# A change to a kernel

A Trainium2 kernel in raw Bass. Each change is traced through the code before it is run; then its result is given, and at the end why.

## The kernel

This version passes the check below. Parts that the changes do not touch are left out, as marked.

~~~python
from contextlib import ExitStack
import concourse.bass as bass
from concourse import mybir
F32 = mybir.dt.float32
BF16 = mybir.dt.bfloat16
I32 = mybir.dt.int32
ALU = mybir.AluOpType
ACT = mybir.ActivationFunctionType
P = 128
BANK = 512
def build_graph_layers(nc, x, src, dst, edge_attr, edge_weight, W_lin, b_lin, W_edge, b_edge,
                       W1, b1, W2, b2, out):
    N, D = x.shape
    E, DE = edge_attr.shape
    T = -(-N // P)
    NP = T * P
    NR = N - (T - 1) * P
    C = -(-E // P)
    ER = E - (C - 1) * P
    K = 4
    PL = C // K
    LROW = K * P
    LR = E - (PL - 1) * LROW
    DX = DE + 2
    NB = -(-NP // BANK)
    EPS = 1e-5
    assert C % K == 0 and PL <= P and D == P and DX <= P
    TC = T + 1
    REC = DE + 8
    STG = 2
    NSTG = 4
    UNIT = STG * NSTG
    UNITS = C // UNIT
    assert C % UNIT == 0 and T % 2 == 1
    table = nc.dram_tensor("node_table", [NP, D], F32, kind="Internal").ap()
    records = nc.dram_tensor("records", [T * P * TC, REC], F32, kind="Internal").ap()
    wmat = nc.dram_tensor("wmat", [NP, NP], F32, kind="Internal").ap()
    with ExitStack() as ctx:
        def sb(name, shape, dt=F32):
            return ctx.enter_context(nc.sbuf_tensor(name, shape, dt))
        def sem(name):
            return ctx.enter_context(nc.semaphore(name))
        def psum(name, shape, dt=F32):
            return ctx.enter_context(nc.psum_tensor(name, shape, dt))
        x_sb = sb("x_sb", [P, T, D])
        z_sb = sb("z_sb", [P, T, D])
# ... lines 47 to 57 left out
        oh_dst = arena_b[:, T * C:2 * T * C]
        rec = sb("rec", [P, 2, TC, REC])
        stage = sb("stage", [P, NSTG, STG, REC])
        metaX = sb("metaX", [P, C, 8])
        metaP = sb("metaP", [P, 3, C])
        edge_acc = sb("edge_acc", [P, T, DX])
        last_row = sb("last_row", [P, D])
        ohd = sb("ohd", [P, 4, P], BF16)
        ohs = sb("ohs", [P, 4, P])
        ohw = sb("ohw", [P, 4, 3, P], BF16)
        hslot = sb("hslot", [P, 4, D])
        iotaF = sb("iotaF", [P, P])
        iotaB = sb("iotaB", [P, P], BF16)
        iotaD = sb("iotaD", [P, P], BF16)
        pcol = sb("pcol", [P, 1])
        ident = sb("ident", [P, P])
        identB = sb("identB", [P, P], BF16)
# ... lines 75 to 78 left out
        ones_col = sb("ones_col", [P, 1])
        listI = sb("listI", [P, 2, LROW + 1], I32)
        listF = sb("listF", [P, 3, LROW])
        ti = sb("ti", [P, 3, C], I32)
        tf = sb("tf", [P, 6, C])
        shiB = sb("shiB", [P, C], BF16)
        tb = sb("tb", [P, C], BF16)
        cumB = sb("cumB", [T, C], BF16)
        before = sb("before", [P, C])
        bad = sb("bad", [P, 4])
        cnt = sb("cnt", [P, 5 * T])
        flagI = sb("flagI", [1, 1], I32)
        slotF = sb("slotF", [P, 2, 3])
        slotI = sb("slotI", [P, 2, 1], I32)
        erow = sb("erow", [P, 2, DX])
# ... lines 94 to 110 left out
        acc = psum("acc", [P, 8 * BANK])
        work = [acc[:, (6 + q) * BANK:(7 + q) * BANK] for q in range(2)]
        x_in = sem("x_in")
# ... lines 114 to 116 left out
        pool_consts = sem("pool_consts")
        consts = sem("consts")
# ... lines 119 to 122 left out
        hi_ready = sem("hi_ready")
        oh_src_ready = sem("oh_src_ready")
        oh_dst_ready = sem("oh_dst_ready")
# ... lines 126 to 130 left out
        pairs_copied = sem("pairs_copied")
        count_done = sem("count_done")
        bad_ready = sem("bad_ready")
        bad_done = sem("bad_done")
        flag_ready = sem("flag_ready")
        ln_var = sem("ln_var")
        ln_std = sem("ln_std")
        z_ready = sem("z_ready")
        table_out = sem("table_out")
        gen_consts = sem("gen_consts")
# ... lines 141 to 148 left out
        scattered = [sem(f"scattered{k}") for k in range(NSTG)]
        rec_in = [sem(f"rec_in{k}") for k in range(2)]
        ohd_ready = sem("ohd_ready")
        ohw_ready = sem("ohw_ready")
        built = sem("built")
        evac = sem("evac")
        diag_taken = sem("diag_taken")
        edge_added = sem("edge_added")
# ... lines 157 to 174 left out
        dve_chain = sem("dve_chain")
        pool_turn = sem("pool_turn")
        HALF = C // 2
        banks = [(b * BANK, min(NP, (b + 1) * BANK)) for b in range(NB)]
        block = ctx.enter_context(nc.Block())
        def sorted_fits(eng):
            eng.wait_ge(flag_ready, 1)
            return eng.value_load(flagI[0:1, 0:1], min_val=0, max_val=1)
        def build_tiles(eng, body):
            for par in range(2):
                body(0, par)
            with eng.Fori(1, T // 2) as tt:
                for par in range(2):
                    body(tt, par)
            body(T // 2, 0)
        @block.sync
        def _(sp):
# ... lines 192 to 209 left out
            sp.dma_start(w2[:, :], W2).then_inc(weights_in, 16)
            sp.dma_start(we[0:DE, :], W_edge).then_inc(weights_in, 16)
            sp.dma_start(we[DE:DE + 1, :], b_lin.rearrange("(a d) -> a d", a=1)).then_inc(weights_in, 16)
            sp.dma_start(be[DE:DE + 1, :], b_edge.rearrange("(a d) -> a d", a=1)).then_inc(weights_in, 16)
            sp.dma_start(b1s[:, :], b1.rearrange("(a d) -> a d", a=1).broadcast_to([P, D])).then_inc(weights_in, 16)
            sp.dma_start(b2s[:, :], b2.rearrange("(a d) -> a d", a=1).broadcast_to([P, D])).then_inc(weights_in, 16)
            fast = sorted_fits(sp)
            with sp.If(fast):
                def stage_load(unit, k, last=False):
                    row = unit * (UNIT * P) + k * (STG * P)
                    if last:
                        at = (C - STG) * P
                        sp.dma_start(stage[:, k, 0, 0:DE], edge_attr[at:at + P, :]).then_inc(stage_in[k], 16)
                        sp.dma_start(stage[0:ER, k, 1, 0:DE], edge_attr[at + P:E, :]).then_inc(stage_in[k], 16)
                    else:
                        sp.dma_start(stage[:, k, :, 0:DE],
                                     edge_attr[bass.ds(row, STG * P), :].rearrange("(c p) f -> p c f", p=P)).then_inc(stage_in[k], 16)
                    sp.dma_start(stage[:, k, :, DE:REC],
                                 metaX[:, bass.ds(unit * UNIT + k * STG, STG), :]).then_inc(stage_in[k], 16)
                for k in range(NSTG):
                    stage_load(0, k)
                with sp.Fori(0, UNITS - 2) as n:
                    for k in range(NSTG):
                        sp.wait_ge(scattered[k], n * (16 * STG) + 16 * STG)
                        stage_load(n + 1, k)
                for k in range(NSTG):
                    sp.wait_ge(scattered[k], (UNITS - 1) * 16 * STG)
                    stage_load(UNITS - 1, k, last=(k == NSTG - 1))
                for k in range(NSTG):
                    sp.wait_ge(scattered[k], UNITS * 16 * STG)
                for t in range(2):
                    sp.dma_start(rec[:, t, :, :], records[t * P * TC:(t + 1) * P * TC, :]
                                 .rearrange("(p j) r -> p j r", p=P)).then_inc(rec_in[t], 16)
                with sp.Fori(1, T // 2) as tt:
                    for par in range(2):
                        sp.wait_ge(built, tt * (2 * TC) + ((par - 1) * TC + 4))
                        sp.dma_start(rec[:, par, :, :], records[bass.ds(tt * (2 * P * TC) + par * P * TC, P * TC), :]
                                     .rearrange("(p j) r -> p j r", p=P)).then_inc(rec_in[par], 16)
                sp.wait_ge(built, (T - 2) * TC + 4)
                sp.dma_start(rec[:, 0, :, :], records[(T - 1) * P * TC:T * P * TC, :]
                             .rearrange("(p j) r -> p j r", p=P)).then_inc(rec_in[0], 16)
                sp.wait_ge(w_stored, 1)
                sp.wait_ge(sum_done, 1)
                for r in range(2):
                    if r:
                        sp.wait_ge(w_used, T + 4)
                    with sp.Fori(0, T // 4) as q:
                        for k in range(4):
                            sp.wait_ge(w_used, q * 4 + (k + 1 + r * T))
                            sp.dma_start(wslot[:, k, :], wmat[bass.ds(q * (4 * P) + k * P, P), :]).then_inc(w_in[k], 16)
                    sp.wait_ge(w_used, (r + 1) * T)
                    sp.dma_start(wslot[:, 0, :], wmat[(T - 1) * P:T * P, :]).then_inc(w_in[0], 16)
            with sp.Else():
                sp.wait_ge(zeros_out, 16 * T)
                with sp.Fori(0, HALF - 1) as i:
                    for k in range(2):
                        sp.wait_ge(chunk_done, 2 * i + k + 1)
                        sp.dma_start(erow[:, k, 0:DE], edge_attr[bass.ds(i * (2 * P) + k * P, P), :]).then_inc(erow_in[k], 16)
                sp.wait_ge(chunk_done, C - 1)
                sp.dma_start(erow[:, 0, 0:DE], edge_attr[(C - 2) * P:(C - 1) * P, :]).then_inc(erow_in[0], 16)
                sp.wait_ge(chunk_done, C)
                sp.dma_start(erow[0:ER, 1, 0:DE], edge_attr[(C - 1) * P:E, :]).then_inc(erow_in[1], 16)
                for r in range(3):
                    sp.wait_ge(z_ready, r + 1)
                    if r:
                        sp.wait_ge(sum_done, r + 1)
                    sp.dma_start(table.rearrange("(t p) f -> p t f", p=P), z_sb[:, :, :]).then_inc(table_out, 16)
                    sp.wait_ge(table_out, 16 * (r + 1))
            sp.wait_ge(out_ready, 1)
            sp.dma_start(out[0:(T - 1) * P, :].rearrange("(t p) f -> p t f", p=P), z_sb[:, 0:T - 1, :]).then_inc(out_done, 16)
            sp.dma_start(out[(T - 1) * P:N, :], z_sb[0:NR, T - 1, :]).then_inc(out_done, 16)
            sp.wait_ge(out_done, 32)
        @block.gpsimd
        def _(pool):
            pool.memset(listI[:, 0, :], -1).then_inc(pads_set, 1)
            pool.memset(listI[:, 1, :], N - 1).then_inc(pads_set, 1)
            pool.memset(listF[:, 2, :], 0.0).then_inc(pads_set, 1)
            pool.iota(iotaF[:, :], [[1, P]], base=0, channel_multiplier=0,
                      allow_small_or_imprecise_dtypes=True).then_inc(pool_consts, 1)
            pool.iota(pcol[:, :], [[0, 1]], base=0, channel_multiplier=1,
                      allow_small_or_imprecise_dtypes=True).then_inc(pool_consts, 1)
            pool.memset(rec[:, 0, :, :], 0.0).then_inc(pads_set, 1)
            pool.memset(x_sb[:, T - 1, :], 0.0).then_inc(pads_set, 1)
            pool.memset(we[:, :], 0.0).then_inc(pads_set, 1)
            pool.memset(zeros[:, :], 0.0).then_inc(pool_consts, 1)
            pool.memset(ones_col[:, :], 1.0).then_inc(pool_consts, 1)
            pool.memset(metaX[:, :, 0:1], 1.0).then_inc(pool_consts, 1)
            pool.memset(edge_acc[:, :, :], 0.0).then_inc(pool_consts, 1)
            pool.wait_ge(hi_ready, 2)
            for t in range(T):
                last = pool.tensor_scalar(oh_dst.rearrange("p (c t) -> p c t", t=T)[:, :, t], tf[:, 1, :], float(t), None,
                                          ALU.is_equal)
            last.then_inc(oh_dst_ready, 1)
            fast = sorted_fits(pool)
            with pool.If(fast):
                pool.wait_ge(zeros_out, 16 * T)
                def scatter(k, c, n=P):
                    pool.indirect_dma_start(
                        out=records[:, :], out_offset=bass.IndirectOffsetOnAxis(
                            ap=stage[0:n, k, c, REC - 1:REC].bitcast(I32), axis=0),
                        in_=stage[0:n, k, c, :], in_offset=None).then_inc(scattered[k], 16)
                with pool.Fori(0, UNITS - 1) as n:
                    for k in range(NSTG):
# ... lines 313 to 316 left out
                for k in range(NSTG):
                    pool.wait_ge(stage_in[k], UNITS * 32 + (16 if k == NSTG - 1 else 0))
                    for c in range(STG):
                        scatter(k, c, ER if k == NSTG - 1 and c == STG - 1 else P)
            with pool.Else():
                pool.iota(iota_n, [[1, NP]], base=0, channel_multiplier=0,
                          allow_small_or_imprecise_dtypes=True).then_inc(gen_consts, 1)
                pool.memset(erow[:, :, :], 1.0).then_inc(gen_consts, 1)
                for r in range(3):
                    pool.wait_ge(table_out, 16 * (r + 1))
                    with pool.Fori(0, HALF) as i:
                        for k in range(2):
# ... lines 329 to 331 left out
                            pool.indirect_dma_start(
                                out=gath[:, k, :], out_offset=None, in_=table[:, :],
                                in_offset=bass.IndirectOffsetOnAxis(ap=slotI[:, k, :], axis=0)).then_inc(gath_in[k], 16)
        @block.scalar
        def _(act):
            act.wait_ge(ln_var, 1)
            act.activation(std[:, :], std[:, :], ACT.Sqrt).then_inc(ln_std, 1)
            def copy_sums(done, dstT, n):
                act.wait_ge(sum_done, done)
                for lo, hi in banks:
                    act.activation(dstT[0:n, lo:hi], acc[0:n, lo:hi], ACT.Copy).then_inc(sum_copied, 1)
            fast = sorted_fits(act)
            with act.If(fast):
                def weigh(tt, u):
                    s, j = u % 4, u % TC
                    act.wait_ge(ohd_ready, tt * (2 * TC) + u + 1)
                    act.activation(ohw[:, s, 2, :], ohs[:, s, :], ACT.Copy,
                                   scale=rec[:, (u // TC) % 2, j, DE + 4:DE + 5]).then_inc(ohw_ready, 1)
                AHEAD = 2
                def take_last(t):
                    act.wait_ge(last_added, t)
                    act.activation(last_row[:, :], work[0][:, 3 * P:4 * P], ACT.Copy).then_inc(last_taken, 1)
                def store_row(tt, par):
                    act.wait_ge(row_ready, tt * 2 + (par + 1))
                    at = wmat[bass.ds(tt * (2 * P) + par * P, P), :]
                    act.dma_start(at, rows[:, par, 1, :]).then_inc(w_out[par], 16)
                def tile(tt, par):
                    t = tt * 2 + par
                    first = isinstance(tt, int) and tt == 0 and par == 0
                    before_ = (tt, 0) if par else (tt - 1, 1)
                    for j in range(TC):
                        u = par * TC + j
                        if not (isinstance(tt, int) and tt == T // 2 and j + AHEAD >= TC):
                            weigh(tt, u + AHEAD)
                        if j == 0:
                            act.wait_ge(row_summed, t + 1)
                            act.wait_ge(edge_added, t + 1)
                        if j == 1:
                            act.activation(hslot[:, par, :], z_sb[:, bass.ds(t, 1), :].rearrange("p a f -> p (a f)"),
                                           ACT.Copy).then_inc(h_ready, 1)
                        if j == 3 and not first:
                            store_row(*before_)
                        if j == TC - 1:
                            if not first:
                                act.wait_ge(w_out[1 - par], before_[0] * 16 + 16)
                            continue
                        act.wait_ge(built, tt * (2 * TC) + (u + 5))
                        if j == 4 and not first:
                            take_last(tt * 2 + par)
                        act.activation(rows[:, par, :, j * P:(j + 1) * P],
                                       work[j % 2][:, 0:2 * P].rearrange("p (m n) -> p m n", m=2), ACT.Copy)
                        act.activation(edge_row[:, par, j, :], work[j % 2][:, 2 * P:2 * P + DX], ACT.Copy).then_inc(evac, 1)
# ... lines 384 to 414 left out
                    def copy_z(t, k, n):
                        act.wait_ge(w_used, n)
                        act.activation(hslot[:, k, :], z_sb[:, bass.ds(t, 1), :].rearrange("p a f -> p (a f)"),
                                       ACT.Copy).then_inc(h_ready, 1)
# ... lines 419 to 424 left out
        def _(pe):
# ... lines 426 to 428 left out
            for f in range(3):
                for k in range(K):
                    mm = pe.transpose(acc[:, f * BANK + k * PL:f * BANK + (k + 1) * PL],
                                      listF[0:PL, f, k * P:(k + 1) * P], ident[0:PL, 0:PL])
            mm.then_inc(lists_t, 1)
            pe.wait_ge(oh_src_ready, 1)
            tot = acc[0:T, 7 * BANK:7 * BANK + C]
            for j in range(T):
                mm = pe.matmul(tot, pick[:, T - 1 - j:2 * T - 1 - j], oh_src[:, j, :], start=(j == 0), stop=(j == T - 1))
            mm.then_inc(tot_done, 1)
            pe.wait_ge(cum_ready, 1)
            for j in range(T):
# ... lines 441 to 443 left out
                pe.matmul(o, triB[:, :], oh_src[:, j, :], start=True, stop=False)
                pe.matmul(o, spread[:, j, :], cumB[:, :], start=False, stop=True).then_inc(rank_done, 1)
            pe.wait_ge(oh_dst_ready, 1)
            G = 5
            pairs = acc[0:G * T, 5 * BANK:5 * BANK + G * T].rearrange("p (c j) -> p c j", c=G)
            src_by_chunk = oh_src.rearrange("p j c -> p c j")
            pe.matmul(pairs, oh_dst[:, 0:G * T], src_by_chunk[:, 0:G, :], start=True, stop=False, skip_group_check=True)
            with pe.Fori(1, C // G) as q:
                pe.matmul(pairs, oh_dst[:, bass.ds(q * (G * T), G * T)], src_by_chunk[:, bass.ds(q * G, G), :],
                          start=False, stop=False, skip_group_check=True)
            mm = pe.matmul(pairs[0:T, 0, :], oh_dst[:, (C // G) * G * T:C * T], src_by_chunk[:, C - 1, :],
                           start=False, stop=True, skip_group_check=True)
            mm.then_inc(pairs_done, 1)
            pe.wait_ge(pairs_copied, 1)
            for g in range(G):
                mm = pe.matmul(acc[0:T, 4 * BANK:4 * BANK + T], ident[0:G * T, g * T:(g + 1) * T],
                               cnt[0:G * T, g * T:(g + 1) * T], start=(g == 0), stop=(g == G - 1))
            mm.then_inc(count_done, 1)
            pe.wait_ge(bad_ready, 1)
            pe.matmul(acc[0:1, 4 * BANK + 64:4 * BANK + 65], bad[:, 2:3], ones_col[:, :], start=True, stop=True).then_inc(bad_done, 1)
            def clear_sums(n, bs):
                for lo, hi in bs:
                    pe.matmul(acc[0:n, lo:hi], zeros[:, 0:n], zeros[:, 0:hi - lo], start=True, stop=False,
                              skip_group_check=True)
            def chunk_sums(r):
                n = DX if r == 0 else P
                clear_sums(n, banks)
                with pe.Fori(0, HALF) as i:
                    for k in range(2):
# ... lines 473 to 480 left out
                        for lo, hi in banks:
                            mm = pe.matmul(acc[0:n, lo:hi], lhs, onehot[:, k, lo:hi], start=False, stop=False,
                                           skip_group_check=True)
                        mm.then_inc(chunk_done, 1)
                if r >= 2:
                    for t in range(T):
# ... lines 487 to 493 left out
            with pe.If(fast):
# ... lines 495 to 497 left out
                def sum_row(tt, par):
                    t = tt * 2 + par
                    pe.wait_ge(row_ready, t + 1)
                    pe.wait_ge(h_ready, t + 1)
                    for lo, hi in banks[:6]:
                        pe.matmul(acc[:, lo:hi], hslot[:, par, :], rows[:, par, 0, lo:hi], start=False, stop=False,
                                  skip_group_check=True)
                def sum_row_last(par):
                    pe.matmul(work[0][:, 3 * P:4 * P], hslot[:, par, :], rows[:, par, 0, 6 * BANK:NP],
                              start=True, stop=True, skip_group_check=True).then_inc(row_summed, 1)
                def chunk(tt, par, j):
                    u = par * TC + j
                    s, b = u % 4, work[j % 2]
                    pe.wait_ge(ohw_ready, tt * (2 * TC) + (u + 1))
                    if j >= 2:
                        pe.wait_ge(evac, tt * (2 * T) + (par * T + j - 1))
# ... lines 514 to 517 left out
                            pe.wait_ge(diag_taken, tt * 2 + par)
                    if j == 4 and not (isinstance(tt, int) and tt == 0 and par == 0):
                        sum_row_last(1 - par)
                    ohs_b = ohs[:, s, :].bitcast(BF16).rearrange("p (n h) -> p n h", h=2)[:, :, 1]
                    pe.matmul(b[:, 0:P], ohd[:, s, :], ohs_b, start=True, stop=True, skip_group_check=True)
                    for m in range(3):
                        pe.matmul(b[:, P:2 * P], ohd[:, s, :], ohw[:, s, m, :], start=(m == 0),
                                  stop=(m == 2 and j < TC - 1), skip_group_check=True)
                    if j == TC - 1:
                        pe.matmul(b[:, P:2 * P], identB[:, :], identB[:, :], start=False, stop=True, skip_group_check=True)
                    pe.matmul(b[:, 2 * P:2 * P + DX], ohs[:, s, :], rec[:, par, j, 0:DX], start=True, stop=True,
                              skip_group_check=True).then_inc(built, 1)
                def tile(tt, par):
                    for j in range(TC):
                        chunk(tt, par, j)
                        if j == 3 and par:
                            sum_row(tt, 0)
                        elif j == 3 and not (isinstance(tt, int) and tt == 0):
                            sum_row(tt - 1, 1)
# ... lines 537 to 541 left out
                pe.sem_inc(sum_done, 1)
                pe.wait_ge(edge_added, T + 2)
                for g in range(-(-T // 4)):
                    if g == 0:
# ... lines 546 to 571 left out
                        def w_tile(k, w_at, h_at):
                            pe.wait_ge(w_in[k], w_at)
                            pe.wait_ge(h_ready, h_at)
                            for lo, hi in banks:
                                mm = pe.matmul(acc[:, lo:hi], hslot[:, k, :], wslot[:, k, lo:hi], start=False,
                                               stop=False, skip_group_check=True)
                            return mm
# ... lines 579 to 597 left out
        def _(dve):
            chain = [0]
            def link(ins):
                chain[0] += 1
                ins.then_inc(dve_chain, 1)
                dve.wait_ge(dve_chain, chain[0])
            def wide(col):
                return col.unsqueeze(2).broadcast_to([P, T, D])
            def layer_norm_relu(r):
                for t in range(T):
                    last = dve.bn_stats(stats[:, t, :], x_sb[:, t, :])
                link(last)
                for t in range(T):
                    last = dve.bn_aggr(mv[:, t, :], stats[:, t, :])
                link(last)
                dve.tensor_scalar(std[:, :], mv[:, :, 1], EPS, None, ALU.add).then_inc(ln_var, 1)
                dve.wait_ge(ln_std, r + 1)
                link(dve.reciprocal(rstd[:, :], std[:, :]))
                link(dve.tensor_tensor(z_sb[:, :, :], x_sb[:, :, :], wide(mv[:, :, 0]), ALU.subtract))
                link(dve.tensor_tensor(z_sb[:, :, :], z_sb[:, :, :], wide(rstd[:, :]), ALU.mult))
            dve.wait_ge(pool_consts, 2)
            dve.tensor_scalar(ident[:, :], iotaF[:, :], pcol[:, :], None, ALU.is_equal)
            dve.tensor_scalar(identB[:, :], iotaF[:, :], pcol[:, :], None, ALU.is_equal)
            dve.tensor_scalar(triB[:, :], iotaF[:, :], pcol[:, :], None, ALU.is_gt)
            dve.tensor_scalar(pick[:, :], iotaF[:, 0:2 * T - 1], float(T - 1), None, ALU.is_equal)
            dve.tensor_scalar(spread[:, :, :], iotaF[0:T, 0:T].unsqueeze(2).broadcast_to([T, T, P]), pcol[0:T, :], None,
                              ALU.is_equal)
            dve.tensor_scalar(sel[:, :], pcol[:, :], float(DE + 1), None, ALU.is_equal)
            dve.tensor_scalar(iotaD[:, :], iotaF[:, :], 1.0, None, ALU.add)
            dve.tensor_copy(iotaB[:, :], iotaF[:, :]).then_inc(consts, 1)
            dve.wait_ge(lists_in, 16 * 7)
            for f in range(2):
                dve.tensor_copy(listF[:, f, :], listI[:, f, 0:LROW]).then_inc(lists_f, 1)
            dve.wait_ge(lists_t, 1)
            for f in range(3):
# ... lines 633 to 635 left out
            S_HI, D_HI, WR, POS, S_LO, D_LO = range(6)
# ... lines 637 to 639 left out
            dve.tensor_scalar(ti[:, 2, :], ti[:, 0, :], 7, None, ALU.arith_shift_right)
            link(dve.tensor_scalar(listI[:, 0, 0:C], ti[:, 1, :], 7, None, ALU.arith_shift_right))
            dve.tensor_copy(shiB[:, :], ti[:, 2, :])
            dve.tensor_copy(tf[:, S_HI, :], ti[:, 2, :]).then_inc(hi_ready, 1)
            dve.tensor_copy(tf[:, D_HI, :], listI[:, 0, 0:C]).then_inc(hi_ready, 1)
            dve.wait_ge(hi_ready, 2)
            for j in range(T):
                last = dve.tensor_scalar(oh_src[:, j, :], shiB[:, :], float(j), None, ALU.is_equal)
            last.then_inc(oh_src_ready, 1)
            link(dve.memset(before[:, :], 0.0))
            tot = acc[0:T, 7 * BANK:7 * BANK + C]
            dve.wait_ge(tot_done, 1)
            dve.wait_ge(pool_consts, 6)
            link(dve.tensor_copy(tf[0:T, POS, :], tot))
            link(dve.tensor_tensor_scan(tf[0:T, WR, :], ones_col[0:T, :].broadcast_to([T, C]),
# ... lines 655 to 657 left out
            link(dve.tensor_scalar(ti[0:T, 2, :], ti[0:T, 2, :], 255, None, ALU.bitwise_and))
            dve.tensor_copy(cumB[:, :], ti[0:T, 2, :]).then_inc(cum_ready, 1)
            for j in range(T):
                dve.wait_ge(rank_done, j + 1)
                if j:
                    dve.wait_ge(rank_taken, j)
                last = dve.copy_predicated(before[:, :], oh_src[:, j, :].bitcast(mybir.dt.uint16),
                                           acc[:, (j % 4) * BANK:(j % 4) * BANK + C])
                last.then_inc(rank_taken, 1)
            dve.wait_ge(rank_taken, T)
            link(dve.tensor_copy(ti[:, 2, :], before[:, :]))
# ... lines 669 to 679 left out
            link(dve.scalar_tensor_tensor(out=tf[:, WR, :], in0=before[:, :], scalar=1.0 / P, in1=tf[:, WR, :],
                                          op0=ALU.mult, op1=ALU.mult))
            link(dve.tensor_tensor(tf[:, POS, :], tf[:, POS, :], tf[:, WR, :], ALU.add))
            dve.tensor_copy(metaX[:, :, 7].bitcast(I32), tf[:, POS, :])
            dve.tensor_scalar(ti[:, 0, :], ti[:, 0, :], P - 1, None, ALU.bitwise_and)
            link(dve.tensor_scalar(ti[:, 1, :], ti[:, 1, :], P - 1, None, ALU.bitwise_and))
            dve.tensor_scalar(metaX[:, :, 5], ti[:, 1, :], 1.0, None, ALU.add)
            dve.tensor_copy(metaX[:, :, 6], ti[:, 0, :])
            dve.tensor_copy(metaX[:, :, 1], metaP[:, 2, :])
            link(dve.tensor_copy(tb[:, :], metaP[:, 2, :]))
            dve.tensor_copy(metaX[:, :, 2], tb[:, :])
            link(dve.tensor_tensor(tf[:, WR, :], metaP[:, 2, :], tb[:, :], ALU.subtract))
            link(dve.tensor_copy(tb[:, :], tf[:, WR, :]))
            dve.tensor_copy(metaX[:, :, 3], tb[:, :])
            link(dve.tensor_tensor(metaX[:, :, 4], tf[:, WR, :], tb[:, :], ALU.subtract))
            G = 5
            dve.wait_ge(pairs_done, 1)
            dve.tensor_copy(cnt[0:G * T, :], acc[0:G * T, 5 * BANK:5 * BANK + G * T]).then_inc(pairs_copied, 1)
            link(dve.memset(bad[:, :], 0.0))
            link(dve.tensor_tensor(listF[0:PL, 0, 0:LROW - 1], listF[0:PL, 1, 0:LROW - 1], listF[0:PL, 1, 1:LROW], ALU.is_gt))
            link(dve.tensor_reduce(bad[0:PL, 0:1], listF[0:PL, 0, 0:LROW - 1], mybir.AxisListType.X, ALU.add))
            link(dve.tensor_tensor(bad[0:PL - 1, 3:4], listF[0:PL - 1, 1, LROW - 1:LROW], listI[0:PL - 1, 1, LROW:LROW + 1], ALU.is_gt))
            dve.wait_ge(count_done, 1)
            link(dve.scalar_tensor_tensor(out=cnt[0:T, 0:T], in0=ident[0:T, 0:T], scalar=-float(P),
                                          in1=acc[0:T, 4 * BANK:4 * BANK + T], op0=ALU.mult, op1=ALU.add))
            link(dve.tensor_reduce(bad[0:T, 1:2], cnt[0:T, 0:T], mybir.AxisListType.X, ALU.max))
            link(dve.tensor_scalar(bad[0:T, 1:2], bad[0:T, 1:2], -float(P), 0.0, ALU.add, ALU.max))
            link(dve.tensor_tensor(bad[:, 2:3], bad[:, 0:1], bad[:, 1:2], ALU.add))
            dve.tensor_tensor(bad[:, 2:3], bad[:, 2:3], bad[:, 3:4], ALU.add).then_inc(bad_ready, 1)
            dve.wait_ge(bad_done, 1)
            dve.tensor_scalar(flagI[:, :], acc[0:1, 4 * BANK + 64:4 * BANK + 65], 0.0, None, ALU.is_equal).then_inc(flag_ready, 1)
            dve.wait_ge(x_in, 32)
            layer_norm_relu(0)
            dve.tensor_scalar(z_sb[:, :, :], z_sb[:, :, :], 0.0, None, ALU.max).then_inc(z_ready, 1)
            dve.wait_ge(weights_in, 16 * 8)
            dve.tensor_tensor(we[DE:DE + 1, :], we[DE:DE + 1, :], be[DE:DE + 1, :], ALU.add).then_inc(bias_sum, 1)
            def take_slots(n, i, k):
                dve.tensor_copy(slotF[:, k, :], metaP[:, :, bass.ds(2 * i + k, 1)].rearrange("p f a -> p (f a)")).then_inc(ew_ready, 1)
            def one_hot(k):
                dve.tensor_scalar(onehot[:, k, :], iota_n, slotF[:, k, 0:1], None, ALU.is_equal).then_inc(oh_ready, 1)
            def weigh_rows(r):
                with dve.Fori(0, HALF) as i:
                    for k in range(2):
                        n = 2 * i + k + 1
                        dve.wait_ge(chunk_done, n + (r + 1) * C)
                        take_slots(n, i, k)
                        dve.tensor_copy(slotI[:, k, :], metaP[:, 1, bass.ds(2 * i + k, 1)]).then_inc(idx_ready, 1)
                        dve.wait_ge(ew_ready, n + (r + 1) * C)
                        one_hot(k)
                        dve.wait_ge(gath_in[k], i * 16 + 16 + r * HALF * 16)
                        dve.tensor_scalar(msg[:, k, :], gath[:, k, :], ones_col[:, :] if r == 0 else slotF[:, k, 2:3],
                                          None, ALU.mult).then_inc(msg_ready, 1)
            fast = sorted_fits(dve)
            with dve.If(fast):
# ... lines 734 to 736 left out
                def one_hots(tt, u):
                    par, j, s = (u // TC) % 2, u % TC, u % 4
                    r = rec[:, par, j, :]
                    if j == 0:
                        dve.wait_ge(rec_in[par], tt * 16 + (16 + 16 * (u // (2 * TC))))
                    dve.wait_ge(built, tt * (2 * TC) + (u + 1))
                    dve.tensor_scalar(ohd[:, s, :], iotaD[:, :], r[:, DE + 5:DE + 6], None, ALU.is_equal)
                    dve.tensor_scalar(ohs[:, s, :], iotaF[:, :], r[:, DE + 6:DE + 7], None, ALU.is_equal)
                    for m in range(2):
                        last = dve.tensor_scalar(ohw[:, s, m, :], iotaB[:, :], r[:, DE + 6:DE + 7],
                                                 r[:, DE + 2 + m:DE + 3 + m], ALU.is_equal, ALU.mult)
                    last.then_inc(ohd_ready, 1)
                AHEAD = 3
                def tile(tt, par):
                    t = tt * 2 + par
                    for j in range(TC):
                        u = par * TC + j
                        if j == 9 and not (isinstance(tt, int) and tt == 0 and par == 0):
                            add_last(t - 1)
                        if not (isinstance(tt, int) and tt == T // 2 and j + AHEAD >= TC):
                            one_hots(tt, u + AHEAD)
                    u = par * TC + TC - 1
                    b = work[(TC - 1) % 2]
                    dve.wait_ge(built, tt * (2 * TC) + (u + 5))
                    dve.wait_ge(evac, tt * (2 * T) + (par * T + T))
                    dst_ = rows[:, par, :, bass.ds(t * P, P)]
                    dve.tensor_tensor(dst_, dst_, b[:, 0:2 * P].rearrange("p (m n) -> p m n", m=2),
                                      ALU.add).then_inc(row_ready, 1)
                    at = edge_acc[:, bass.ds(t, 1), :].rearrange("p a f -> p (a f)")
                    dve.wait_ge(edge_added, t + 2)
                    dve.tensor_tensor(at, at, b[:, 2 * P:2 * P + DX], ALU.add).then_inc(diag_taken, 1)
                    dve.wait_ge(diag_taken, t + 1)
                    dve.tensor_tensor(edge_acc[:, :, :], edge_acc[:, :, :], edge_row[:, par, :, :],
                                      ALU.add).then_inc(edge_added, 1)
                def add_last(t):
                    dve.wait_ge(last_taken, t + 1)
                    dve.tensor_tensor(sumT[:, 6 * BANK:NP], sumT[:, 6 * BANK:NP], last_row[:, :],
                                      ALU.add).then_inc(last_added, 1)
# ... lines 775 to 818 left out
_INS = ['x', 'src', 'dst', 'edge_attr_64', 'edge_weight', 'L0_gnn_W_lin', 'L0_gnn_b_lin', 'L0_gnn_W_edge',
        'L0_gnn_b_edge', 'L1_gnn_W1', 'L1_gnn_b1', 'L1_gnn_W2', 'L1_gnn_b2']
def kernel(**inputs):
# ... lines 822 to 827 left out
    for name in _INS:
        a = _np.ascontiguousarray(inputs[name])
        arrays[f"in_{name}_dram"] = a
        args.append(nc.dram_tensor(f"in_{name}_dram", a.shape, _mybir.dt.from_np(a.dtype), kind="ExternalInput").ap())
    out = nc.dram_tensor("out_dram", inputs["x"].shape, _mybir.dt.float32, kind="ExternalOutput").ap()
# ... lines 833 to 836 left out
~~~

## The check

Each version is built for the chip and then run in the instruction-level simulator with its race detector on. The run must end, and the outputs must be finite and agree with the reference within bounds. A version can fail by a data race, a semaphore race, a deadlock, NaN or inf, wrong values, a read of memory that it has not written, or a refusal by the build. The simulator fills memory that was never written with NaN and refuses most reads of bytes that still belong to an earlier tile. The race detector takes semaphore waits and drains, with what follows from them, as order. Queue order serves between TensorE's matmuls and transposes, except in the row-tile case below; on another engine it does not order a compute instruction's write after an earlier compute instruction's read, whatever the distance. It also counts as data races, when nothing orders them, two engines on one PSUM bank and 32-partition quadrant, reads included; two matmuls from different row tiles of one tiling mode into one bank and quadrant; and two Pool instructions in which different Q7 cores both read or both write the same 16 partitions, the cores being counted from each operand's start partition. A wait on an engine's compute instruction covers its earlier compute instructions. Most reads of SBUF or PSUM bytes last written under another tensor's name are refused, padding included.

## Change 1, to the kernel above

~~~diff
--- before.py
+++ after.py
@@ -26,7 +26,8 @@
     EPS = 1e-5
     assert C % K == 0 and PL <= P and D == P and DX <= P
     TC = T + 1
-    REC = DE + 8
+    MX = 6
+    REC = DE + MX
     STG = 2
     NSTG = 4
     UNIT = STG * NSTG
@@ -58,17 +59,16 @@
         oh_dst = arena_b[:, T * C:2 * T * C]
         rec = sb("rec", [P, 2, TC, REC])
         stage = sb("stage", [P, NSTG, STG, REC])
-        metaX = sb("metaX", [P, C, 8])
+        metaX = sb("metaX", [P, C, MX])
         metaP = sb("metaP", [P, 3, C])
         edge_acc = sb("edge_acc", [P, T, DX])
         last_row = sb("last_row", [P, D])
-        ohd = sb("ohd", [P, 4, P], BF16)
+        ohd = sb("ohd", [P, 4, P])
         ohs = sb("ohs", [P, 4, P])
-        ohw = sb("ohw", [P, 4, 3, P], BF16)
+        ohw = sb("ohw", [P, 4, P])
         hslot = sb("hslot", [P, 4, D])
         iotaF = sb("iotaF", [P, P])
-        iotaB = sb("iotaB", [P, P], BF16)
-        iotaD = sb("iotaD", [P, P], BF16)
+        iotaD = sb("iotaD", [P, P])
         pcol = sb("pcol", [P, 1])
         ident = sb("ident", [P, P])
         identB = sb("identB", [P, P], BF16)
@@ -82,11 +82,15 @@
         ti = sb("ti", [P, 3, C], I32)
         tf = sb("tf", [P, 6, C])
         shiB = sb("shiB", [P, C], BF16)
-        tb = sb("tb", [P, C], BF16)
+        dhiB = sb("dhiB", [P, C], BF16)
         cumB = sb("cumB", [T, C], BF16)
         before = sb("before", [P, C])
         bad = sb("bad", [P, 4])
         cnt = sb("cnt", [P, 5 * T])
+        rowsum = sb("rowsum", [T, 1])
+        upto = sb("upto", [T, T])
+        unitF = sb("unitF", [1, T])
+        unitI = sb("unitI", [1, T + 1], I32)
         flagI = sb("flagI", [1, 1], I32)
         slotF = sb("slotF", [P, 2, 3])
         slotI = sb("slotI", [P, 2, 1], I32)
@@ -131,6 +135,8 @@
         pairs_copied = sem("pairs_copied")
         count_done = sem("count_done")
         bad_ready = sem("bad_ready")
+        rowsum_ready = sem("rowsum_ready")
+        cum_done = sem("cum_done")
         bad_done = sem("bad_done")
         flag_ready = sem("flag_ready")
         ln_var = sem("ln_var")
@@ -228,26 +234,32 @@
                                  metaX[:, bass.ds(unit * UNIT + k * STG, STG), :]).then_inc(stage_in[k], 16)
                 for k in range(NSTG):
                     stage_load(0, k)
-                with sp.Fori(0, UNITS - 2) as n:
-                    for k in range(NSTG):
-                        sp.wait_ge(scattered[k], n * (16 * STG) + 16 * STG)
-                        stage_load(n + 1, k)
+                def next_units(first, end):
+                    with sp.If(first < end):
+                        with sp.Fori(first, end) as n:
+                            for k in range(NSTG):
+                                sp.wait_ge(scattered[k], n * (16 * STG) + 16 * STG)
+                                stage_load(n + 1, k)
+                def unit(t):
+                    return sp.value_load(unitI[0:1, bass.ds(t, 1)], min_val=0, max_val=UNITS - 2)
+                def load_records(t, par):
+                    sp.wait_ge(edge_added, t + 1)
+                    sp.dma_start(rec[:, par, :, :], records[bass.ds(t * (P * TC), P * TC), :]
+                                 .rearrange("(p j) r -> p j r", p=P)).then_inc(rec_in[par], 16)
+                with sp.Fori(0, (T - 3) // 2) as tt:
+                    for par in range(2):
+                        next_units(unit(tt * 2 + par), unit(tt * 2 + (par + 1)))
+                        load_records(tt * 2 + par, par)
+                next_units(unit(T - 3), unit(T - 2))
+                load_records(T - 3, (T - 3) % 2)
+                next_units(unit(T - 2), UNITS - 2)
                 for k in range(NSTG):
                     sp.wait_ge(scattered[k], (UNITS - 1) * 16 * STG)
                     stage_load(UNITS - 1, k, last=(k == NSTG - 1))
                 for k in range(NSTG):
                     sp.wait_ge(scattered[k], UNITS * 16 * STG)
-                for t in range(2):
-                    sp.dma_start(rec[:, t, :, :], records[t * P * TC:(t + 1) * P * TC, :]
-                                 .rearrange("(p j) r -> p j r", p=P)).then_inc(rec_in[t], 16)
-                with sp.Fori(1, T // 2) as tt:
-                    for par in range(2):
-                        sp.wait_ge(built, tt * (2 * TC) + ((par - 1) * TC + 4))
-                        sp.dma_start(rec[:, par, :, :], records[bass.ds(tt * (2 * P * TC) + par * P * TC, P * TC), :]
-                                     .rearrange("(p j) r -> p j r", p=P)).then_inc(rec_in[par], 16)
-                sp.wait_ge(built, (T - 2) * TC + 4)
-                sp.dma_start(rec[:, 0, :, :], records[(T - 1) * P * TC:T * P * TC, :]
-                             .rearrange("(p j) r -> p j r", p=P)).then_inc(rec_in[0], 16)
+                for t in (T - 2, T - 1):
+                    load_records(t, t % 2)
                 sp.wait_ge(w_stored, 1)
                 sp.wait_ge(sum_done, 1)
                 for r in range(2):
@@ -261,6 +273,7 @@
                     sp.dma_start(wslot[:, 0, :], wmat[(T - 1) * P:T * P, :]).then_inc(w_in[0], 16)
             with sp.Else():
                 sp.wait_ge(zeros_out, 16 * T)
+                sp.wait_ge(gen_consts, 2)
                 with sp.Fori(0, HALF - 1) as i:
                     for k in range(2):
                         sp.wait_ge(chunk_done, 2 * i + k + 1)
@@ -295,18 +308,13 @@
             pool.memset(ones_col[:, :], 1.0).then_inc(pool_consts, 1)
             pool.memset(metaX[:, :, 0:1], 1.0).then_inc(pool_consts, 1)
             pool.memset(edge_acc[:, :, :], 0.0).then_inc(pool_consts, 1)
-            pool.wait_ge(hi_ready, 2)
-            for t in range(T):
-                last = pool.tensor_scalar(oh_dst.rearrange("p (c t) -> p c t", t=T)[:, :, t], tf[:, 1, :], float(t), None,
-                                          ALU.is_equal)
-            last.then_inc(oh_dst_ready, 1)
             fast = sorted_fits(pool)
             with pool.If(fast):
                 pool.wait_ge(zeros_out, 16 * T)
                 def scatter(k, c, n=P):
                     pool.indirect_dma_start(
                         out=records[:, :], out_offset=bass.IndirectOffsetOnAxis(
-                            ap=stage[0:n, k, c, REC - 1:REC].bitcast(I32), axis=0),
+                            ap=stage[0:n, k, c, DE + 4:DE + 5].bitcast(I32), axis=0),
                         in_=stage[0:n, k, c, :], in_offset=None).then_inc(scattered[k], 16)
                 with pool.Fori(0, UNITS - 1) as n:
                     for k in range(NSTG):
@@ -345,8 +353,8 @@
                 def weigh(tt, u):
                     s, j = u % 4, u % TC
                     act.wait_ge(ohd_ready, tt * (2 * TC) + u + 1)
-                    act.activation(ohw[:, s, 2, :], ohs[:, s, :], ACT.Copy,
-                                   scale=rec[:, (u // TC) % 2, j, DE + 4:DE + 5]).then_inc(ohw_ready, 1)
+                    act.activation(ohw[:, s, :], ohs[:, s, :], ACT.Copy,
+                                   scale=rec[:, (u // TC) % 2, j, DE + 1:DE + 2]).then_inc(ohw_ready, 1)
                 AHEAD = 2
                 def take_last(t):
                     act.wait_ge(last_added, t)
@@ -451,7 +459,7 @@
             with pe.Fori(1, C // G) as q:
                 pe.matmul(pairs, oh_dst[:, bass.ds(q * (G * T), G * T)], src_by_chunk[:, bass.ds(q * G, G), :],
                           start=False, stop=False, skip_group_check=True)
-            mm = pe.matmul(pairs[0:T, 0, :], oh_dst[:, (C // G) * G * T:C * T], src_by_chunk[:, C - 1, :],
+            mm = pe.matmul(pairs[0:T, 0, :], oh_dst[:, (C - 1) * T:C * T], src_by_chunk[:, C - 1, :],
                            start=False, stop=True, skip_group_check=True)
             mm.then_inc(pairs_done, 1)
             pe.wait_ge(pairs_copied, 1)
@@ -459,6 +467,9 @@
                 mm = pe.matmul(acc[0:T, 4 * BANK:4 * BANK + T], ident[0:G * T, g * T:(g + 1) * T],
                                cnt[0:G * T, g * T:(g + 1) * T], start=(g == 0), stop=(g == G - 1))
             mm.then_inc(count_done, 1)
+            pe.wait_ge(rowsum_ready, 1)
+            pe.matmul(acc[0:1, 4 * BANK + 128:4 * BANK + 128 + T], rowsum[:, :], upto[:, :], start=True,
+                      stop=True).then_inc(cum_done, 1)
             pe.wait_ge(bad_ready, 1)
             pe.matmul(acc[0:1, 4 * BANK + 64:4 * BANK + 65], bad[:, 2:3], ones_col[:, :], start=True, stop=True).then_inc(bad_done, 1)
             def clear_sums(n, bs):
@@ -518,11 +529,10 @@
                             pe.wait_ge(diag_taken, tt * 2 + par)
                     if j == 4 and not (isinstance(tt, int) and tt == 0 and par == 0):
                         sum_row_last(1 - par)
-                    ohs_b = ohs[:, s, :].bitcast(BF16).rearrange("p (n h) -> p n h", h=2)[:, :, 1]
-                    pe.matmul(b[:, 0:P], ohd[:, s, :], ohs_b, start=True, stop=True, skip_group_check=True)
-                    for m in range(3):
-                        pe.matmul(b[:, P:2 * P], ohd[:, s, :], ohw[:, s, m, :], start=(m == 0),
-                                  stop=(m == 2 and j < TC - 1), skip_group_check=True)
+                    upper = [o[:, s, :].bitcast(BF16).rearrange("p (n h) -> p n h", h=2)[:, :, 1] for o in (ohd, ohs)]
+                    pe.matmul(b[:, 0:P], upper[0], upper[1], start=True, stop=True, skip_group_check=True)
+                    pe.matmul(b[:, P:2 * P], ohd[:, s, :], ohw[:, s, :], start=True, stop=(j < TC - 1),
+                              skip_group_check=True)
                     if j == TC - 1:
                         pe.matmul(b[:, P:2 * P], identB[:, :], identB[:, :], start=False, stop=True, skip_group_check=True)
                     pe.matmul(b[:, 2 * P:2 * P + DX], ohs[:, s, :], rec[:, par, j, 0:DX], start=True, stop=True,
@@ -622,9 +632,9 @@
             dve.tensor_scalar(pick[:, :], iotaF[:, 0:2 * T - 1], float(T - 1), None, ALU.is_equal)
             dve.tensor_scalar(spread[:, :, :], iotaF[0:T, 0:T].unsqueeze(2).broadcast_to([T, T, P]), pcol[0:T, :], None,
                               ALU.is_equal)
+            dve.tensor_scalar(upto[:, :], iotaF[0:T, 0:T], pcol[0:T, :], None, ALU.is_ge)
             dve.tensor_scalar(sel[:, :], pcol[:, :], float(DE + 1), None, ALU.is_equal)
-            dve.tensor_scalar(iotaD[:, :], iotaF[:, :], 1.0, None, ALU.add)
-            dve.tensor_copy(iotaB[:, :], iotaF[:, :]).then_inc(consts, 1)
+            dve.tensor_scalar(iotaD[:, :], iotaF[:, :], 1.0, None, ALU.add).then_inc(consts, 1)
             dve.wait_ge(lists_in, 16 * 7)
             for f in range(2):
                 dve.tensor_copy(listF[:, f, :], listI[:, f, 0:LROW]).then_inc(lists_f, 1)
@@ -640,12 +650,16 @@
             dve.tensor_scalar(ti[:, 2, :], ti[:, 0, :], 7, None, ALU.arith_shift_right)
             link(dve.tensor_scalar(listI[:, 0, 0:C], ti[:, 1, :], 7, None, ALU.arith_shift_right))
             dve.tensor_copy(shiB[:, :], ti[:, 2, :])
+            dve.tensor_copy(dhiB[:, :], listI[:, 0, 0:C])
             dve.tensor_copy(tf[:, S_HI, :], ti[:, 2, :]).then_inc(hi_ready, 1)
             dve.tensor_copy(tf[:, D_HI, :], listI[:, 0, 0:C]).then_inc(hi_ready, 1)
             dve.wait_ge(hi_ready, 2)
             for j in range(T):
                 last = dve.tensor_scalar(oh_src[:, j, :], shiB[:, :], float(j), None, ALU.is_equal)
             last.then_inc(oh_src_ready, 1)
+            for t in range(T):
+                last = dve.tensor_scalar(oh_dst.rearrange("p (c t) -> p c t", t=T)[:, :, t], dhiB[:, :], float(t), None, ALU.is_equal)
+            last.then_inc(oh_dst_ready, 1)
             link(dve.memset(before[:, :], 0.0))
             tot = acc[0:T, 7 * BANK:7 * BANK + C]
             dve.wait_ge(tot_done, 1)
@@ -680,19 +694,16 @@
             link(dve.scalar_tensor_tensor(out=tf[:, WR, :], in0=before[:, :], scalar=1.0 / P, in1=tf[:, WR, :],
                                           op0=ALU.mult, op1=ALU.mult))
             link(dve.tensor_tensor(tf[:, POS, :], tf[:, POS, :], tf[:, WR, :], ALU.add))
-            dve.tensor_copy(metaX[:, :, 7].bitcast(I32), tf[:, POS, :])
+            dve.tensor_copy(metaX[:, :, 4].bitcast(I32), tf[:, POS, :])
             dve.tensor_scalar(ti[:, 0, :], ti[:, 0, :], P - 1, None, ALU.bitwise_and)
             link(dve.tensor_scalar(ti[:, 1, :], ti[:, 1, :], P - 1, None, ALU.bitwise_and))
-            dve.tensor_scalar(metaX[:, :, 5], ti[:, 1, :], 1.0, None, ALU.add)
-            dve.tensor_copy(metaX[:, :, 6], ti[:, 0, :])
-            dve.tensor_copy(metaX[:, :, 1], metaP[:, 2, :])
-            link(dve.tensor_copy(tb[:, :], metaP[:, 2, :]))
-            dve.tensor_copy(metaX[:, :, 2], tb[:, :])
-            link(dve.tensor_tensor(tf[:, WR, :], metaP[:, 2, :], tb[:, :], ALU.subtract))
-            link(dve.tensor_copy(tb[:, :], tf[:, WR, :]))
-            dve.tensor_copy(metaX[:, :, 3], tb[:, :])
-            link(dve.tensor_tensor(metaX[:, :, 4], tf[:, WR, :], tb[:, :], ALU.subtract))
+            dve.tensor_scalar(metaX[:, :, 3], ti[:, 1, :], 1.0, None, ALU.add)
+            dve.tensor_copy(metaX[:, :, 2], ti[:, 0, :])
+            link(dve.tensor_copy(metaX[:, :, 1], metaP[:, 2, :]))
             G = 5
+            dve.wait_ge(x_in, 32)
+            layer_norm_relu(0)
+            dve.tensor_scalar(z_sb[:, :, :], z_sb[:, :, :], 0.0, None, ALU.max).then_inc(z_ready, 1)
             dve.wait_ge(pairs_done, 1)
             dve.tensor_copy(cnt[0:G * T, :], acc[0:G * T, 5 * BANK:5 * BANK + G * T]).then_inc(pairs_copied, 1)
             link(dve.memset(bad[:, :], 0.0))
@@ -700,17 +711,23 @@
             link(dve.tensor_reduce(bad[0:PL, 0:1], listF[0:PL, 0, 0:LROW - 1], mybir.AxisListType.X, ALU.add))
             link(dve.tensor_tensor(bad[0:PL - 1, 3:4], listF[0:PL - 1, 1, LROW - 1:LROW], listI[0:PL - 1, 1, LROW:LROW + 1], ALU.is_gt))
             dve.wait_ge(count_done, 1)
+            dve.tensor_reduce(rowsum[:, :], acc[0:T, 4 * BANK:4 * BANK + T], mybir.AxisListType.X, ALU.add).then_inc(rowsum_ready, 1)
             link(dve.scalar_tensor_tensor(out=cnt[0:T, 0:T], in0=ident[0:T, 0:T], scalar=-float(P),
                                           in1=acc[0:T, 4 * BANK:4 * BANK + T], op0=ALU.mult, op1=ALU.add))
             link(dve.tensor_reduce(bad[0:T, 1:2], cnt[0:T, 0:T], mybir.AxisListType.X, ALU.max))
             link(dve.tensor_scalar(bad[0:T, 1:2], bad[0:T, 1:2], -float(P), 0.0, ALU.add, ALU.max))
             link(dve.tensor_tensor(bad[:, 2:3], bad[:, 0:1], bad[:, 1:2], ALU.add))
+            dve.wait_ge(cum_done, 1)
+            link(dve.memset(unitI[:, :], 0))
+            link(dve.tensor_scalar(unitF[:, :], acc[0:1, 4 * BANK + 128:4 * BANK + 128 + T], float(UNIT * P - 1), None, ALU.add))
+            link(dve.tensor_copy(unitI[:, 1:T + 1], unitF[:, :]))
+            link(dve.tensor_scalar(unitI[:, 1:T + 1], unitI[:, 1:T + 1], (UNIT * P).bit_length() - 1, None,
+                                   ALU.arith_shift_right))
+            link(dve.tensor_scalar(unitF[:, 0:1], unitI[:, T - 2:T - 1], float(UNITS - 2), None, ALU.is_gt))
+            link(dve.tensor_tensor(bad[0:1, 2:3], bad[0:1, 2:3], unitF[:, 0:1], ALU.add))
             dve.tensor_tensor(bad[:, 2:3], bad[:, 2:3], bad[:, 3:4], ALU.add).then_inc(bad_ready, 1)
             dve.wait_ge(bad_done, 1)
             dve.tensor_scalar(flagI[:, :], acc[0:1, 4 * BANK + 64:4 * BANK + 65], 0.0, None, ALU.is_equal).then_inc(flag_ready, 1)
-            dve.wait_ge(x_in, 32)
-            layer_norm_relu(0)
-            dve.tensor_scalar(z_sb[:, :, :], z_sb[:, :, :], 0.0, None, ALU.max).then_inc(z_ready, 1)
             dve.wait_ge(weights_in, 16 * 8)
             dve.tensor_tensor(we[DE:DE + 1, :], we[DE:DE + 1, :], be[DE:DE + 1, :], ALU.add).then_inc(bias_sum, 1)
             def take_slots(n, i, k):
@@ -740,12 +757,9 @@
                     if j == 0:
                         dve.wait_ge(rec_in[par], tt * 16 + (16 + 16 * (u // (2 * TC))))
                     dve.wait_ge(built, tt * (2 * TC) + (u + 1))
-                    dve.tensor_scalar(ohd[:, s, :], iotaD[:, :], r[:, DE + 5:DE + 6], None, ALU.is_equal)
-                    dve.tensor_scalar(ohs[:, s, :], iotaF[:, :], r[:, DE + 6:DE + 7], None, ALU.is_equal)
-                    for m in range(2):
-                        last = dve.tensor_scalar(ohw[:, s, m, :], iotaB[:, :], r[:, DE + 6:DE + 7],
-                                                 r[:, DE + 2 + m:DE + 3 + m], ALU.is_equal, ALU.mult)
-                    last.then_inc(ohd_ready, 1)
+                    dve.tensor_scalar(ohd[:, s, :], iotaD[:, :], r[:, DE + 3:DE + 4], None, ALU.is_equal)
+                    dve.tensor_scalar(ohs[:, s, :], iotaF[:, :], r[:, DE + 2:DE + 3], None,
+                                      ALU.is_equal).then_inc(ohd_ready, 1)
                 AHEAD = 3
                 def tile(tt, par):
                     t = tt * 2 + par
~~~

### Trace

1. The diff, hunk by hunk.
- `REC` goes from `DE + 8` to `DE + 6`; `rec`, `stage`, `records` narrow.
- `metaX` has 6 columns; `ohd`, `ohw`, `iotaD` become fp32; `iotaB` goes.
- `tb` goes; `dhiB`, `rowsum`, `upto`, `unitF`, `unitI` are new.
- Semaphores `rowsum_ready`, `cum_done` are new.
- SP fast path: stage loads and `rec` loads interleave, bounded by `unitI`, gated by `edge_added` instead of `built`.
- SP else path: a wait on `gen_consts`.
- Pool: the `oh_dst` build and its `hi_ready` wait go; the scatter index moves to `DE + 4`.
- ScalarE `weigh`: output `ohw[:, s, :]`, scale column `DE + 1`.
- PE: last `pairs` matmul slices from `(C - 1) * T`; a new matmul writes bank 4, columns 128 onward.
- PE `chunk`: one fp32 matmul replaces three bf16 ones.
- DVE: builds `upto`, `dhiB`, `oh_dst`; repacks `metaX`; layer norm moves earlier; new `rowsum` and `unitI` code; `one_hots` loses the `ohw` writes.

2. Sizes. `sum_row_last` writes P columns from `rows[:, par, 0, 6 * BANK:NP]`, so NP = 3072 + 128 = 3200, T = 25, TC = 26, `G * T` = 125, `UNIT * P` = 1024. C is not printed. Per partition `ohd` grows by 1024 bytes, `ohw` falls from 3072 to 2048, `iotaD` gains the 256 that `iotaB` frees, and `rec`, `stage`, `metaX` shrink. The new tensors add a few hundred bytes, so no space sum is needed.

3. Do the record columns agree? Writers: column 0 is Pool's 1.0, 1 is the weight `metaP[:, 2, :]`, 2 is `ti[:, 0, :]` low bits, 3 is `ti[:, 1, :]` low bits plus 1, 4 is the position. Readers: scale `DE + 1`, `ohs` from `DE + 2`, `ohd` from `DE + 3`, scatter index `DE + 4`. All four match. Column 5 of `metaX` has no printed writer, yet `stage_load` copies `DE:REC` and the scatter carries it into `records` and `rec`. No compute line reads `DE + 5`: the edge matmul reads `0:DX`, which ends at `DE + 1`. The unwritten column travels by DMA only, on the fast path and after `flag_ready`; it is a possible later fault.

4. `oh_dst` on DVE. `dhiB` is written before the two copies that increment `hi_ready`, and `dve.wait_ge(hi_ready, 2)` covers earlier DVE instructions. PE reads after `pe.wait_ge(oh_dst_ready, 1)`, now incremented by the last DVE compare. The removed Pool wait guarded only the removed loop. In the tail matmul the old slice `(C // G) * G * T:C * T` had to be T wide to fit `pairs[0:T, 0, :]`, so `(C // G) * G = C - 1` and the new slice is identical.

5. Constants. `upto` is written before the `iotaD` instruction that carries `then_inc(consts, 1)`. PE reads `upto` after `rowsum_ready`, an increment on a later DVE instruction, which covers the write.

6. Moved layer norm. `dve.wait_ge(x_in, 32)` moves with it. ScalarE's first lines are `wait_ge(ln_var, 1)` and the Sqrt, ahead of `sorted_fits`, so `ln_std` arrives without needing `flag_ready`. PE stalls at `pairs_copied` a little longer; no cycle forms.

7. The new bank 4 traffic. PE fills `acc[0:T, 4 * BANK:4 * BANK + T]` (bank 4, partitions 0–24, columns 0–24) and increments `count_done`. DVE then runs, in program order:
- `dve.wait_ge(count_done, 1)`
- `tensor_reduce(rowsum, acc[0:T, 4 * BANK:4 * BANK + T]).then_inc(rowsum_ready, 1)`
- `link(scalar_tensor_tensor(out=cnt[0:T, 0:T], ..., in1=acc[0:T, 4 * BANK:4 * BANK + T]))`

PE runs `pe.wait_ge(rowsum_ready, 1)` and then `pe.matmul(acc[0:1, 4 * BANK + 128:4 * BANK + 128 + T], rowsum, upto, start=True, stop=True)`, which writes bank 4, partition 0, columns 128–152.

Is that matmul ordered against the second DVE read? `rowsum_ready` reaches 1 when the reduce completes. That covers the reduce and earlier DVE work, not the `scalar_tensor_tensor` issued after it. In the other direction, `dve.wait_ge(cum_done, 1)` stands four linked instructions after the `scalar_tensor_tensor`. `link` increments `dve_chain`, and no PE line between `count_done` and the matmul waits on it. Both blocks are fully printed here. So a PE write and a DVE read of bank 4, quadrant 0 (partitions 0–31) have no order either way. The columns differ, but the Trainium skill, "PSUM — Partial Sum Buffer", states that different addresses in one bank and quadrant still collide between engines, and the check counts such a pair as a data race. This code precedes every `If(fast)`, so each run executes it.

8. The other bank 4 pairs. In the passing version the only PE write after `count_done` waited on `bad_ready`, which follows all DVE reads. That wait remains: the read of columns 128–152 follows `cum_done` and precedes the instruction incrementing `bad_ready`, and the read of column 64 follows `bad_done`. Only the pair in step 7 is open.

9. `unitI`. `upto[p, n]` is 1 for n ≥ p, so the matmul yields running edge totals per tile. Adding 1023 and shifting by `(1024).bit_length() - 1` = 10 gives the ceiling in units; `unitI[0]` = 0 from the memset. Each step is linked. Entry 23 (`T - 2`) is compared with `UNITS - 2` and folds into `bad`, so the `max_val` of `value_load` holds on the fast path for the highest index loaded, 23. SP reads after `flag_ready`, a later DVE increment.

10. SP loop. `Fori(0, 11)` loads tiles 0–21; tile 22 follows, then 23 and 24. Slot 0 gets 13 loads and slot 1 gets 12, as before. `next_units(first, end)` at its last trip n = end − 1 waits `scattered[k] ≥ end * 32`, so units 0 to end − 1 have landed before tile t is read. The ranges chain from 0 to `UNITS - 2`, the old trip count. For slot reuse: DVE waits `edge_added ≥ t + 2` inside tile t and increments once at its end, which implies two earlier increments and a value of t + 3 after tile t. `load_records(2, 0)` waits for 3 (tile 0 done), tile 12 for 13 (tile 10), tile 24 for 25 (tile 22). The tile's increment follows the wait on `built` for its last chunk, covering all readers of the slot. The two early increments are in lines left out. Reads of `records` now overlap later scatters to other rows, a fast-path matter after step 7.

11. `chunk`. Upper halves of fp32 0.0 and 1.0 are exact bf16 values; `ohd` × `ohw` is fp32 on both sides, and at j = 25 the `identB` matmul adds without `start`, onto columns whose bits the fp32 matmul just set. `ohw` has ScalarE as sole writer, gated by `ohd_ready`, which follows DVE's `built` wait. Part of `chunk` is left out. The Trainium skill does not say whether `If(first < end)` over loaded values builds.

12. Weighing. The bank 4 pair of step 7 is unordered on every schedule and both branches, and occurs before `flag_ready`. The unwritten `metaX` column and the overlap on `records` come later and are only possible. No printed operand breaks an engine rule. The forecast is a data race: PE's running-total matmul against DVE's `scalar_tensor_tensor` read in PSUM bank 4, quadrant 0.

Verdict before the run: it fails with a data race (chance of passing: 4 in 100).

### Result

The version failed with a data race.

~~~text
PsumBankConflict: PSUM bank conflict (core 0): PE WRITE(acc) and the earlier DVE READ(acc) both use PSUM bank 4, partitions 0-31, and nothing orders them: the earlier instruction is DVE instruction #183 and engine PE is only synchronized with DVE instructions through #182.
Prior Instruction I-3873 : DVE TensorScalarPtr out=[dt.float32@cnt_set:[[125, 25], [1, 25]]] in=[dt.float32@ident_set:[[128, 25], [1, 25]], -128, dt.float32@acc_set+2048:[[4096, 25], [1, 25]]] op0=AluOpType.mult reverse0=False op1=AluOpType.add reverse1=False apply_transpose=False is_tensor_scalar_addr=False is_scalar_tensor_tensor=True is_tensor_tensor_scan=False negate_second_output=False  update:S[dve_chain]++1
Current Instruction I-2101 :  PE Matmult wait:S[rowsum_ready]>=1 out=[dt.float32@acc_set+2176:[[4096, 1], [1, 25]]] in=[dt.float32@upto_set:[[25, 25], [1, 25]], dt.float32@rowsum_set:[[1, 25], [1, 1]]] start_tensor_calc=True stop_tensor_calc=True tile_size=(32, 32) tile_position=(0, 0)  update:S[cum_done]++1
~~~

## Trying a fix

Step 7 found this fault. DVE #183, I-3873, is the `scalar_tensor_tensor`. `rowsum_ready` sits on the reduce, #182, so I-2101 may write bank 4 during that read. The repair makes the increment follow both reads. Step 3's unwritten `metaX` column 5 is filled too.

~~~diff
--- before.py
+++ after.py
@@ -307,5 +307,5 @@
             pool.memset(zeros[:, :], 0.0).then_inc(pool_consts, 1)
             pool.memset(ones_col[:, :], 1.0).then_inc(pool_consts, 1)
-            pool.memset(metaX[:, :, 0:1], 1.0).then_inc(pool_consts, 1)
+            pool.memset(metaX[:, :, :], 1.0).then_inc(pool_consts, 1)
             pool.memset(edge_acc[:, :, :], 0.0).then_inc(pool_consts, 1)
             fast = sorted_fits(pool)
@@ -712,7 +712,7 @@
             link(dve.tensor_tensor(bad[0:PL - 1, 3:4], listF[0:PL - 1, 1, LROW - 1:LROW], listI[0:PL - 1, 1, LROW:LROW + 1], ALU.is_gt))
             dve.wait_ge(count_done, 1)
-            dve.tensor_reduce(rowsum[:, :], acc[0:T, 4 * BANK:4 * BANK + T], mybir.AxisListType.X, ALU.add).then_inc(rowsum_ready, 1)
             link(dve.scalar_tensor_tensor(out=cnt[0:T, 0:T], in0=ident[0:T, 0:T], scalar=-float(P),
                                           in1=acc[0:T, 4 * BANK:4 * BANK + T], op0=ALU.mult, op1=ALU.add))
+            dve.tensor_reduce(rowsum[:, :], acc[0:T, 4 * BANK:4 * BANK + T], mybir.AxisListType.X, ALU.add).then_inc(rowsum_ready, 1)
             link(dve.tensor_reduce(bad[0:T, 1:2], cnt[0:T, 0:T], mybir.AxisListType.X, ALU.max))
             link(dve.tensor_scalar(bad[0:T, 1:2], bad[0:T, 1:2], -float(P), 0.0, ALU.add, ALU.max))
~~~

With the reduce second, `rowsum_ready` follows both DVE reads, while the later DVE read of columns 128 onward still waits for `cum_done`. No semaphore count changes. The full `metaX` memset precedes the printed DVE writes through `pool_consts >= 6`. The remaining risk lies in the fast path that the race kept from being judged: the bounded SP loops, the overlap of scatters with `records` loads, and the two early `edge_added` increments in left-out lines. A pass is likely. Chance of passing: 80 in 100.

The patched version passed the check.

The run confirms that both DVE reads now precede `rowsum_ready`, which cures the race; the patched version was not run on a chip. No run tested the `metaX` memset alone, so its need is not proven. "Step 3's unwritten `metaX` column 5" is a guess at left-out lines: step 3 found only that no printed line writes it.

## Why change 1 failed

Two engines need an order per PSUM bank and 32-partition quadrant, even on disjoint columns; the check applies this rule, and the Trainium skill, "PSUM — Partial Sum Buffer", states it. Before the change, PE's next write to the bank waited on `bad_ready`, which DVE increments after its reads. A chip would be harmed whenever the two accesses overlap in time: that page reports a collision error and mostly wrong data for the reader.

The trace in hindsight. Step 7 decided it and named the reported pair. One count in it is loose: between the `scalar_tensor_tensor` and the `cum_done` wait stand three instructions (reduce, `tensor_scalar`, `tensor_tensor`), so "four linked instructions after" holds only with the read itself counted. Step 8 calls the `bad` matmul the only PE write to bank 4 after `count_done`; it is the next one, since `clear_sums(n, banks)` in `chunk_sums` writes that bank later, after `flag_ready`.

Step 11's doubt is settled: `If(first < end)` builds, since the run reached the simulator. Step 10's overlap on `records` remains in the patched version and passed the simulator, which settles nothing about the chip. Step 10 inferred from the printed waits two early `edge_added` increments whose lines are left out, and step 11 saw only part of `chunk`.

To carry over. When a matmul is added into free columns of a PSUM bank that another engine reads, check every access of that engine to the same bank and quadrant. Each must either be ordered before the matmul, for instance by a wait on an increment that the access itself or a later compute instruction of that engine carries, or be ordered after the matmul, as the read behind `cum_done` is. An increment on the instruction that produced the matmul's operand is not enough when a read follows it that does not wait for the matmul.
